# A change to a kernel

A Trainium2 kernel in Tile. Each change is traced through the code before it is run; then its result is given, and at the end why.

## The inputs

The reference program's inputs, by name, type and shape:

~~~text
L0_attn_x: float32 [4, 512, 128]
L0_attn_WQ: float32 [128, 128]
L0_attn_WK: float32 [128, 128]
L0_attn_WV: float32 [128, 128]
L0_attn_WO: float32 [128, 128]
L0_ffn_Wr: float32 [128, 8]
L0_ffn_W1: float32 [8, 128, 512]
L0_ffn_b1: float32 [8, 512]
L0_ffn_W2: float32 [8, 512, 128]
L0_ffn_b2: float32 [8, 128]
L1_attn_ln1_g: float32 [128]
L1_attn_ln1_b: float32 [128]
L1_attn_Wq: float32 [128, 1024]
L1_attn_bq: float32 [1024]
L1_attn_Wk: float32 [128, 1024]
L1_attn_bk: float32 [1024]
L1_attn_Wv: float32 [128, 1024]
L1_attn_bv: float32 [1024]
L1_attn_Wg: float32 [128, 1024]
L1_attn_bg: float32 [1024]
L1_attn_decay_logit: float32 [16]
L1_attn_Wo: float32 [1024, 128]
L1_attn_bo: float32 [128]
L1_attn_ln2_g: float32 [128]
L1_attn_ln2_b: float32 [128]
L1_attn_W1: float32 [128, 512]
L1_attn_b1: float32 [512]
L1_attn_W2: float32 [512, 128]
L1_attn_b2: float32 [128]
L1_ffn_w1_w: float32 [512, 128]
L1_ffn_w1_s: float32 [512]
L1_ffn_w2_w: float32 [512, 128]
L1_ffn_w2_s: float32 [512]
L1_ffn_h1_w: float32 [512, 512]
L1_ffn_h1_s: float32 [512]
L1_ffn_h2_w: float32 [512, 512]
L1_ffn_h2_s: float32 [512]
L1_ffn_w3_w: float32 [128, 512]
L1_ffn_w3_s: float32 [128]
~~~

## The kernel

This version passes the check below.

~~~python
import math
from contextlib import ExitStack
import concourse.bass as bass
import concourse.tile as tile
from concourse import mybir
from concourse.bass import ts
from concourse.masks import make_identity
from concourse._compat import with_exitstack
F32 = mybir.dt.float32
F32R = mybir.dt.float32r
I32 = mybir.dt.int32
BF16 = mybir.dt.bfloat16
AF = mybir.ActivationFunctionType
ALU = mybir.AluOpType
AX = mybir.AxisListType
PSUM = bass.MemoryType.PSUM
DRAM = bass.MemoryType.DRAM
P = 128
D = 128
NB = 4
S = 512
TB = S // P
NT = NB * TB
EPS = 1e-5
NEG = -1e30
H0, DK, HP, NG = 16, 8, 32, 4
RS, RZ, RM = 32, 33, 35
E, F, FC = 8, 512, 4
CAP = max(1, int(NB * S * 1.25 / E))
NCC = 8
SCALE1 = 64 ** -0.5
@with_exitstack
def block_kernel(ctx: ExitStack, tc: tile.TileContext, i: dict, out: bass.AP):
    nc = tc.nc
    const = ctx.enter_context(tc.tile_pool(name="const", bufs=1))
    state = ctx.enter_context(tc.tile_pool(name="state", bufs=1))
    wpool = ctx.enter_context(tc.tile_pool(name="wpool", bufs=1))
    small = ctx.enter_context(tc.tile_pool(name="small", bufs=4))
    work = ctx.enter_context(ExitStack())
    ypool = work.enter_context(tc.tile_pool(name="ypool", bufs=2))
    att = work.enter_context(tc.tile_pool(name="att", bufs=2))
    stk = work.enter_context(tc.tile_pool(name="stk", bufs=1))
    ew = work.enter_context(tc.tile_pool(name="ew", bufs=3))
    rt = work.enter_context(tc.tile_pool(name="rt", bufs=1))
    scr = work.enter_context(tc.tile_pool(name="scr", bufs=NB, space=DRAM))
    ps_s = work.enter_context(tc.tile_pool(name="ps_s", bufs=2, space=PSUM))
    ps_o = work.enter_context(tc.tile_pool(name="ps_o", bufs=1, space=PSUM))
    ps_d = work.enter_context(tc.tile_pool(name="ps_d", bufs=2, space=PSUM))
    def mm(*args, **kwargs):
        return tc.keep_in_program_order(nc.tensor.matmul(*args, **kwargs))
    def transpose(dst, src):
        tc.keep_in_program_order(nc.tensor.transpose(dst, src, ident))
    class Turn:
        tile = ps_d.tile
    turn = Turn()
    def bank(name, tag="pt", shape=(P, S)):
        return ps_d.tile(list(shape), F32, tag=tag, name=name, bufs=2 if tag == "pt" else 1)
    def load(pool, name, src, shape, queue=nc.sync):
        t = pool.tile(shape, F32, name=f"w_{name}", tag=f"w_{name}")
        queue.dma_start(t, src)
        return t
    def blk(t, b):
        return t[:, ts(b, TB), :]
    def tiles(t):
        return t.rearrange("p (t q) -> p t q", q=P)
    xs = state.tile([P, NT, D], F32, name="xs")
    x_v = i["x"].rearrange("(n p) d -> p n d", p=P)
    nc.sync.dma_start(blk(xs, 0), blk(x_v, 0))
    wq, wk, wv, wo0 = (load(const, n, i[n], [P, D], nc.scalar) for n in ("WQ", "WK", "WV", "WO"))
    mhalf = const.tile([P, TB], F32, name="mhalf")
    nc.gpsimd.memset(mhalf, -0.5)
    ident = const.tile([P, P], F32, name="ident")
    make_identity(nc, ident)
    identb = const.tile([P, P], BF16, name="identb")
    make_identity(nc, identb)
    mask_q = const.tile([P, 2, P], BF16, name="mask_q")
    nc.gpsimd.memset(mask_q, 0.0)
    nc.gpsimd.affine_select(
        out=mask_q, in_=mask_q, compare_op=ALU.is_ge, fill=NEG, base=0,
        pattern=[[0, 2], [-1, P]], channel_multiplier=1,
    )
    def layernorm(src, dst):
        st = small.tile([P, TB, 6], F32, tag="ln_st", name="ln_st")
        mv = small.tile([P, TB, 2], F32, tag="ln_mv", name="ln_mv")
        ve = small.tile([P, TB], F32, tag="ln_ve", name="ln_ve")
        rs = small.tile([P, TB], F32, tag="ln_rs", name="ln_rs")
        for t in range(TB):
            nc.vector.bn_stats(st[:, t, :], src[:, t, :])
        for t in range(TB):
            nc.vector.bn_aggr(mv[:, t, :], st[:, t, :])
        nc.vector.tensor_scalar(ve, mv[:, :, 1], EPS, None, ALU.add)
        nc.gpsimd.tensor_tensor(rs, ve, mhalf, ALU.pow)
        for t in range(TB):
            nc.vector.tensor_scalar(
                dst[:, t, :], src[:, t, :], mv[:, t, 0:1], rs[:, t : t + 1],
                ALU.subtract, ALU.mult,
            )
    def flip(src):
        pt = turn.tile([P, TB, P], F32, tag="pt", name="pt")
        for t in range(TB):
            transpose(pt[:, t, :], src[:, t, :])
        return pt
    def flat(pt):
        return pt.rearrange("p t q -> p (t q)")
    def normed(src):
        y = ypool.tile([P, TB, D], F32, tag="y", name="y")
        layernorm(src, y)
        return y
    def turned(y, gain=None, shift=None):
        yT = ypool.tile([P, S], F32, tag="yT", name="yT", bufs=3)
        if gain is None:
            nc.scalar.copy(yT, flat(flip(y)))
        else:
            nc.scalar.activation(yT, flat(flip(y)), AF.Identity, bias=shift, scale=gain)
        return yT
    def run(stage):
        for _ in stage:
            pass
    def weave(main, side, share=1.0):
        ahead, behind = 0.0, 0.0
        for took in main:
            ahead += took
            while side is not None and behind < ahead:
                took = next(side, None)
                if took is None:
                    side = None
                else:
                    behind += took * share
        if side is not None:
            run(side)
    def chain(*stages):
        for stage in stages:
            yield from stage
    scale0 = 1.0 / math.sqrt(DK)
    qs = [stk.tile([P, 2, S], F32R, name=f"qs{g}") for g in range(NG)]
    ks = [stk.tile([P, 2, S], F32R, name=f"ks{g}") for g in range(NG)]
    vs = stk.tile([P, TB, H0, HP], F32, name="vs")
    def project(b):
        y = normed(blk(xs, b))
        yield 5.0
        yT = turned(y)
        yield 1.5
        pqk = ps_s.tile([P, 2, S], F32, tag="s", name="pqk")
        mm(pqk[:, 0, :], lhsT=wq, rhs=yT, start=True, stop=True)
        yield 0.9
        mm(pqk[:, 1, :], lhsT=wk, rhs=yT, start=True, stop=True)
        hl = att.tile([P, 2, 2, S], F32R, tag="hl", name="hl", bufs=1)
        rows = []
        for x, n in enumerate("qk"):
            nc.scalar.copy(hl[:, x, 0, :], pqk[:, x, :])
            nc.vector.tensor_tensor(hl[:, x, 1, :], pqk[:, x, :], hl[:, x, 0, :], ALU.subtract)
            d = scr.tile([P, 2, 2, S], F32, tag=f"rows_{n}", name=f"rows_{n}")
            for half in range(2):
                nc.sync.dma_start(
                    d[:, half] if n == "q" else d[:, :, half],
                    hl[:, x, half].bitcast(F32).unsqueeze(1).to_broadcast([P, 2, S]),
                )
            rows.append(d.rearrange("(n h d) a b s -> h (d a b) n s", h=2, d=DK))
        for g in range(NG):
            for dst, src in ((qs[g], rows[0]), (ks[g], rows[1])):
                for h2 in range(2):
                    nc.sync.dma_start(
                        dst[64 * h2 : 64 * h2 + RS].bitcast(F32), src[h2, :, 2 * g : 2 * g + 2]
                    )
        yield 0.9
        pv = turn.tile([P, TB, D], F32, tag="pt", name="pv")
        for t in range(TB):
            mm(pv[:, t, :], lhsT=yT[:, ts(t, P)], rhs=wv, start=True, stop=True)
        nc.vector.tensor_copy(vs[:, :, :, 0:DK], pv.rearrange("p t (h d) -> p t h d", d=DK))
        yield 1.0
    def score(rows, lhs, rhs, t, pairs, lo, hi):
        n = hi - lo
        ps = ps_s.tile([P, 2, S], F32, tag="s", name="s")
        v = ps[:, :, : len(pairs) * n].rearrange("p j (i n) -> p j i n", n=n)
        for x, pr in enumerate(pairs):
            for j in range(2):
                r = slice(64 * j, 64 * j + rows)
                mm(v[:, j, x, :], lhsT=lhs[r, pr, ts(t, P)], rhs=rhs[r, pr, lo:hi],
                   start=(x == 0), stop=False, skip_group_check=True)
        return v
    def maxima(g):
        mx = att.tile([P, TB, 2, 2], F32, tag="mx", name="mx")
        for t, pairs in ((0, (0, 1)), (1, (0, 1)), (2, (0,)), (2, (1,)), (3, (0,)), (3, (1,))):
            v = score(RZ, qs[g], ks[g], t, pairs, 0, (t + 1) * P)
            for j in range(2):
                mm(v[:, j, :, ts(t, P)], lhsT=identb, rhs=mask_q[:, : len(pairs), :],
                   start=False, stop=True, skip_group_check=True)
            nc.vector.tensor_reduce(
                mx[:, t, pairs[0] : pairs[-1] + 1, :].rearrange("p i j -> p j i"),
                v, AX.X, ALU.max, negate=True,
            )
            yield 1.0
        mh = att.tile([P, TB, 2, 2, 2], F32R, tag="mh", name="mh")
        nc.vector.tensor_copy(mh[..., 0], mx)
        nc.vector.tensor_tensor(mh[..., 1], mx, mh[..., 0], ALU.subtract)
        yield 1.0
        pm = turn.tile([8, TB, P], F32, tag="pt", name="pm")
        for t in range(TB):
            transpose(pm[:, t, :], mh[:, t].rearrange("p i j x -> p (i j x)").bitcast(F32))
        mT = att.tile([8, S], F32R, tag="mT", name="mT")
        nc.scalar.copy(mT, pm.rearrange("r t q -> r (t q)"))
        for pr in range(2):
            for j in range(2):
                h = 2 * pr + j
                nc.sync.dma_start(
                    qs[g][64 * j + RZ : 64 * j + RM, pr, :].bitcast(F32),
                    mT[2 * h : 2 * h + 2, :].bitcast(F32),
                )
        yield 0.5
    class Weights:
        def __init__(self, big):
            self.big, self.late = big, None
            self.o = att.tile([P, TB, D], F32, tag="o", name="o", bufs=1)
        def group(self, g):
            po = ps_o.tile([P, S], F32, tag="po", name="po")
            exs = {}
            def unit(t, pairs):
                ps = score(RM, ks[g], qs[g], t, pairs, t * P, S)
                nq = S - t * P
                ex = self.big.tile([P, 2, S], F32, tag="ex", name="ex", bufs=4)
                e = ex[:, :, : len(pairs) * nq].rearrange("p j (i n) -> p j i n", n=nq)
                nc.scalar.activation(e, ps, AF.Exp, scale=scale0)
                nc.gpsimd.affine_select(
                    out=e[..., 0:P], in_=e[..., 0:P], compare_op=ALU.is_ge, fill=0.0, base=0,
                    pattern=[[0, 2], [0, len(pairs)], [1, P]], channel_multiplier=-1,
                )
                for x, pr in enumerate(pairs):
                    exs[t, pr] = e[:, :, x, :]
            def values(t):
                for pr in range(2):
                    for j in range(2):
                        h = 2 * pr + j
                        mm(po[ts(h, HP), t * P :], lhsT=vs[:, t, NG * g + h, :],
                           rhs=exs[t, pr][:, j, :], start=(t == 0), stop=(t == TB - 1))
            def finish():
                values(TB - 1)
                oT = att.tile([P, S], F32, tag="oT", name="oT", bufs=1)
                nc.scalar.copy(oT, po)
                yield 1.5
                pt = flip(tiles(oT)).rearrange("p t (h r) -> p t h r", r=HP)
                rd = small.tile([P, TB, NG], F32, tag="rd", name="rd")
                nc.vector.reciprocal(rd, pt[:, :, :, DK])
                nc.vector.tensor_tensor(
                    self.o[:, :, ts(g, HP)].rearrange("p t (h d) -> p t h d", d=DK),
                    pt[:, :, :, 0:DK],
                    rd.unsqueeze(3).to_broadcast([P, TB, NG, DK]),
                    ALU.mult,
                )
                yield 0.5
            plan = ((0, (0,)), (0, (1,)), (1, (0,)), (1, (1,)), (2, (0, 1)), (3, (0, 1)))
            for u, (t, pairs) in enumerate(plan):
                unit(t, pairs)
                yield 0.5
                if u == 0 and self.late is not None:
                    yield from self.late
                if u in (2, 4, 5):
                    values({2: 0, 4: 1, 5: 2}[u])
                    yield 1.0
            self.late = finish()
        def output(self, b):
            if self.late is not None:
                yield from self.late
            yield 1.0
            ot = att.tile([P, S], F32, tag="ot", name="ot", bufs=1)
            nc.scalar.copy(ot, flat(flip(self.o)))
            yield 1.0
            pa = turn.tile([P, TB, D], F32, tag="pt", name="pa")
            for t in range(TB):
                mm(pa[:, t, :], lhsT=ot[:, ts(t, P)], rhs=wo0, start=True, stop=True)
            nc.vector.tensor_tensor(blk(xs, b), blk(xs, b), pa, ALU.add)
            yield 1.0
    yTs, wTs, wds = {}, {}, {}
    taken = rt.tile([P, 2 * E], F32, name="taken")
    def route(b):
        y = normed(blk(xs, b))
        yield 5.0
        yT = yTs[b] = turned(y)
        yield 1.0
        pl = turn.tile([P, TB, E], F32, tag="pt", name="pl")
        for t in range(TB):
            mm(pl[:, t, :], lhsT=yT[:, ts(t, P)], rhs=wr, start=True, stop=True)
        def wide(t, n=E):
            return t.unsqueeze(2).to_broadcast([P, t.shape[1], n])
        revb = rev.unsqueeze(1).to_broadcast([P, TB, E])
        m = rt.tile([P, TB], F32, name="rt_m", tag="rt_m")
        nc.vector.tensor_reduce(m, pl, AX.X, ALU.max)
        pb = rt.tile([P, TB, E], F32, name="rt_p", tag="rt_p")
        nc.vector.tensor_tensor(pb, pl, wide(m), ALU.subtract)
        nc.scalar.activation(pb, pb, AF.Exp)
        sm = rt.tile([P, TB], F32, name="rt_s", tag="rt_s")
        nc.vector.tensor_reduce(sm, pb, AX.X, ALU.add)
        nc.vector.reciprocal(sm, sm)
        nc.vector.tensor_tensor(pb, pb, wide(sm), ALU.mult)
        oh = rt.tile([P, TB, 2, E], F32, name="rt_oh", tag="rt_oh")
        tv = rt.tile([P, TB, 2], F32, name="rt_tv", tag="rt_tv")
        eq = rt.tile([P, TB, E], F32, name="rt_eq", tag="rt_eq")
        for k in range(2):
            nc.vector.tensor_reduce(tv[:, :, k], pb, AX.X, ALU.max)
            nc.vector.tensor_tensor(eq, pb, wide(tv[:, :, k]), ALU.is_equal)
            nc.vector.tensor_tensor(eq, eq, revb, ALU.mult)
            first = rt.tile([P, TB], F32, name=f"rt_first{k}", tag=f"rt_first{k}")
            nc.vector.tensor_reduce(first, eq, AX.X, ALU.max)
            nc.vector.tensor_tensor(oh[:, :, k, :], revb, wide(first), ALU.is_equal)
            if k == 0:
                nc.vector.scalar_tensor_tensor(pb, oh[:, :, k, :], -2.0, pb, ALU.mult, ALU.add)
        den = rt.tile([P, TB], F32, name="rt_den", tag="rt_den")
        nc.vector.tensor_reduce(den, tv, AX.X, ALU.add)
        nc.vector.reciprocal(den, den)
        nc.vector.tensor_tensor(tv, tv, wide(den, 2), ALU.mult)
        ohf = oh.rearrange("p n k e -> p n (k e)")
        pre = rt.tile([P, TB + 1, 2 * E], F32, name="rt_pre", tag="rt_pre")
        if b == 0:
            nc.vector.memset(taken, 0.0)
        nc.vector.memset(pre[:, 0, :], 0.0)
        for t in range(TB):
            nc.vector.tensor_tensor(pre[:, t + 1, :], pre[:, t, :], ohf[:, t, :], ALU.add)
        yield 9.0
        pr = bank("pr", shape=(P, TB + 1, 2 * E))
        mm(pr[:, 0:TB, :], lhsT=upper, rhs=ohf, start=True, stop=False)
        mm(pr[:, 0:TB, :], lhsT=ones, rhs=pre[:, 0:TB, :], start=False, stop=True)
        mm(pr[:, TB, :], lhsT=ones, rhs=pre[:, TB, :], start=True, stop=True)
        rank = rt.tile([P, TB, 2 * E], F32, name="rt_rank", tag="rt_rank")
        nc.vector.tensor_tensor(
            rank, pr[:, 0:TB, :], taken.unsqueeze(1).to_broadcast([P, TB, 2 * E]), ALU.add
        )
        nc.vector.tensor_tensor(taken, taken, pr[:, TB, :], ALU.add)
        wk2 = rt.tile([P, TB * 2, E], F32, name="rt_wk", tag="rt_wk")
        nc.vector.scalar_tensor_tensor(
            wk2.rearrange("p n e -> p (n e)"), rank.rearrange("p n k -> p (n k)"), CAP + 0.5,
            ohf.rearrange("p n k -> p (n k)"), ALU.is_le, ALU.mult,
        )
        nc.vector.tensor_tensor(wk2, wk2, wide(tv.rearrange("p n k -> p (n k)")), ALU.mult)
        w = rt.tile([P, TB, E], F32, name="rt_w", tag="rt_w")
        w4 = wk2.rearrange("p (n k) e -> p n k e", k=2)
        nc.vector.tensor_tensor(w, w4[:, :, 0, :], w4[:, :, 1, :], ALU.add)
        yield 3.0
        pw = turn.tile([E, TB, P], F32, tag="pt", name="pw")
        for t in range(TB):
            transpose(pw[:, t, :], w[:, t, :])
        wT = wTs[b] = rt.tile([E, S], F32, name="wT", tag="wT", bufs=2)
        nc.scalar.copy(wT, pw.rearrange("e t q -> e (t q)"))
        wd = wds[b] = scr.tile([E, S], F32, tag="wd", name="wd")
        nc.sync.dma_start(wd, wT)
        yield 1.0
    ews = {}
    def fetch(n):
        if n < NB * E and n not in ews:
            e = n % E
            w1 = ew.tile([P, F], F32, tag="ew1", name="ew1")
            nc.sync.dma_start(w1, i["E1"][e])
            w2 = ew.tile([P, FC, D], F32, tag="ew2", name="ew2")
            nc.sync.dma_start(w2, i["E2"][e].rearrange("(c p) d -> p c d", p=P))
            ews[n] = (w1, w2)
    def experts(b, moe):
        acc = moe.tile([P, S], F32, tag="acc", name="acc", bufs=1)
        late = None
        def second(e, hT, w2, wb):
            py = bank("py", "sum")
            for c in range(FC):
                mm(py, lhsT=w2[:, c, :], rhs=hT[c], start=(c == 0), stop=(c == FC - 1))
                yield 0.86
            yw = moe.tile([P, S], F32, tag="yw", name="yw")
            nc.vector.tensor_tensor(yw, py, wb, ALU.mult)
            nc.gpsimd.tensor_tensor(acc, acc, yw, ALU.add)
        for e in range(E):
            n = b * E + e
            fetch(n)
            w1, w2 = ews.pop(n)
            wb = moe.tile([P, S], F32, tag="wb", name="wb", bufs=3)
            nc.sync.dma_start(wb, wds[b][e : e + 1, :].to_broadcast([P, S]))
            fetch(n + 1)
            fetch(n + 2)
            hT = []
            for c in range(FC):
                ph = bank("ph")
                mm(ph, lhsT=w1[:, ts(c, P)], rhs=yTs[b], start=True, stop=True)
                h = moe.tile([P, S], F32, tag="hT", name="hT", bufs=8)
                nc.scalar.activation(h, ph, AF.Gelu, bias=mb1[:, e * FC + c : e * FC + c + 1])
                hT.append(h)
                yield 0.86
            if late is None:
                pb2 = bank("pb2")
                mm(pb2, lhsT=mb2, rhs=wTs[b], start=True, stop=True)
                nc.vector.tensor_copy(acc, pb2)
                yield 0.86
            else:
                yield from second(*late)
            late = (e, hT, w2, wb)
        yield from second(*late)
        yield 2.0
        nc.vector.tensor_tensor(blk(xs, b), blk(xs, b), flip(tiles(acc)), ALU.add)
        yield 0.5
    xins = {}
    def recurrence(b, rec):
        def channels(c):
            def proj(w):
                pp = bank("pp")
                mm(pp, lhsT=w[:, ts(c, P)], rhs=yT, start=True, stop=True)
                return pp
            def col(t):
                return t[:, c : c + 1]
            pk = proj(lk)
            yield 0.86
            k = rec.tile([P, S], F32, tag="k", name="k")
            nc.scalar.activation(k, pk, AF.Identity, bias=col(bk))
            pv = proj(lv)
            kv = rec.tile([P, S], F32, tag="kv", name="kv")
            nc.vector.scalar_tensor_tensor(kv, pv, col(bv), k, ALU.add, ALU.mult)
            st = rec.tile([P, S], F32, tag="st", name="st")
            nc.vector.tensor_tensor_scan(
                st, col(dec).to_broadcast([P, S]), kv, 0.0, ALU.mult, ALU.add
            )
            yield 0.86
            pg = proj(lg)
            g = rec.tile([P, S], F32, tag="g", name="g")
            nc.scalar.activation(g, pg, AF.Tanh, bias=col(bgh), scale=0.5)
            yield 0.86
            pq = proj(lq)
            qst = rec.tile([P, S], F32, tag="qst", name="qst")
            nc.vector.scalar_tensor_tensor(qst, pq, col(bq), st, ALU.add, ALU.mult)
            oc = rec.tile([P, S], F32, tag="oc", name="oc", bufs=3)
            nc.vector.scalar_tensor_tensor(oc, g, 1.0, qst, ALU.add, ALU.mult)
            yield 0.86
            late.append((c, oc))
        def output(c, oc):
            mm(por, lhsT=lo[:, c, :], rhs=oc, start=(c == 0), stop=(c == NCC - 1))
        xin = xins[b] = state.tile([P, TB, D], F32, tag="xin", name="xin", bufs=2)
        layernorm(blk(xs, b), xin)
        y = normed(xin)
        yield 8.0
        yT = turned(y, ln1g, ln1b)
        yield 1.0
        por = bank("por", "sum")
        late = []
        for c in range(NCC):
            yield from channels(c)
            if len(late) > 1:
                output(*late.pop(0))
                yield 0.86
        for x in late:
            yield 1.0
            output(*x)
        oT = rec.tile([P, S], F32, tag="oT1", name="oT1", bufs=1)
        nc.scalar.activation(oT, por, AF.Identity, bias=bo, scale=SCALE1 / 2)
        yield 2.0
        nc.vector.tensor_tensor(xin, xin, flip(tiles(oT)), ALU.add)
        yield 0.5
    def feed(b, ff):
        xin = xins.pop(b)
        y = normed(xin)
        yield 5.0
        hT = turned(y, ln2g, ln2b)
        yield 1.0
        f = []
        for c in range(FC):
            pf = bank("pf")
            mm(pf, lhsT=fw1[:, ts(c, P)], rhs=hT, start=True, stop=True)
            x = ff.tile([P, S], F32, tag="h", name="f", bufs=4)
            nc.scalar.activation(x, pf, AF.Gelu, bias=fb1[:, c : c + 1])
            f.append(x)
            yield 0.86
        nc.gpsimd.tensor_tensor(blk(xs, b), blk(xs, b), xin, ALU.add)
        py = bank("pff", "sum")
        for c in range(FC):
            mm(py, lhsT=fw2[:, c, :], rhs=f[c], start=(c == 0), stop=(c == FC - 1))
            yield 0.86
        fo = ff.tile([P, S], F32, tag="h", name="fo", bufs=4)
        nc.scalar.activation(fo, py, AF.Identity, bias=fb2)
        yield 2.0
        nc.vector.tensor_tensor(blk(xs, b), blk(xs, b), flip(tiles(fo)), ALU.add)
        yield 0.5
    out_v = out.rearrange("b (t p) d -> p b t d", p=P)
    def ternary(b, tern):
        def halves(src, hi, lo, c):
            nc.vector.tensor_copy(hi, src)
            eng = nc.gpsimd if c % 2 == 0 else nc.vector
            eng.tensor_tensor(lo, src, hi, ALU.subtract)
        def pair(tag, bufs):
            return [tern.tile([P, S], F32R, tag=f"{tag}{x}", name=f"{tag}{x}", bufs=bufs) for x in "hl"]
        def mm2(ps, w, xs2, start, stop):
            for n, x in enumerate(xs2):
                mm(ps, lhsT=w, rhs=x, start=start and n == 0, stop=stop and n == 1)
        y = normed(blk(xs, b))
        yield 5.0
        pt = flat(flip(y))
        yT = pair("yT", 1)
        nc.scalar.copy(yT[0], pt)
        nc.vector.tensor_tensor(yT[1], pt, yT[0], ALU.subtract)
        yield 2.0
        src = []
        for c in range(FC):
            pa = bank("pa1")
            mm2(pa, rw["w1_w"][:, 0, ts(c, P)], yT, True, True)
            a = tern.tile([P, S], F32, tag="a", name="a")
            nc.scalar.activation(a, pa, AF.Silu, scale=s1[:, c : c + 1])
            yield 0.5
            pb = bank("pb1")
            mm2(pb, rw["w2_w"][:, 0, ts(c, P)], yT, True, True)
            h = tern.tile([P, S], F32, tag="h", name="h", bufs=4)
            nc.vector.scalar_tensor_tensor(h, pb, s2[:, c : c + 1], a, ALU.mult, ALU.mult)
            p = pair("hh", 8)
            halves(h, p[0], p[1], c)
            src.append(p)
            yield 0.5
        for w, s in ((rw["h1_w"], sh1), (rw["h2_w"], sh2)):
            yield 1.5
            dst = []
            for o in range(FC):
                ph = bank("ph1")
                for c in range(FC):
                    mm2(ph, w[:, c, ts(o, P)], src[c], c == 0, c == FC - 1)
                    yield 0.46
                h = tern.tile([P, S], F32, tag="h", name="h", bufs=4)
                nc.scalar.activation(h, ph, AF.Gelu, scale=s[:, o : o + 1])
                p = pair("hh", 8)
                halves(h, p[0], p[1], o)
                dst.append(p)
            src = dst
        yield 1.5
        py = bank("py3", "sum")
        for c in range(FC):
            mm2(py, rw["w3_w"][:, c, :], src[c], c == 0, c == FC - 1)
            yield 0.46
        yo = tern.tile([P, S], F32, tag="h", name="yo", bufs=4)
        nc.vector.tensor_scalar(yo, py, w3s, None, ALU.mult)
        yield 1.5
        res = tern.tile([P, TB, D], F32, tag="h", name="res", bufs=4)
        nc.vector.tensor_tensor(res, blk(xs, b), flip(tiles(yo)), ALU.add)
        nc.sync.dma_start(out_v[:, b], res)
    tern_w = {
        n: i[n].rearrange("(c p) o -> p c o", p=P) for n in ("w1_w", "w2_w", "h1_w", "h2_w", "w3_w")
    }
    rw = {n: wpool.tile(list(v.shape), F32R, name=f"r_{n}", tag=f"r_{n}") for n, v in tern_w.items()}
    odd = const.tile([P, len(rw)], F32, name="odd")
    wide_weights = const.tile([1, 1], I32, name="wide_weights")
    def round_weights(pool):
        for n, (key, v) in enumerate(tern_w.items()):
            w = pool.tile(list(v.shape), F32, tag="stage", name="stage", bufs=1)
            nc.sync.dma_start(w, v)
            yield 3.0
            nc.gpsimd.tensor_copy(rw[key], w)
            nc.gpsimd.tensor_tensor(w, w, rw[key], ALU.subtract)
            nc.vector.tensor_reduce(
                odd[:, n : n + 1], w, AX.XY, ALU.max, apply_absolute_value=True
            )
            yield 3.0
        any_odd = const.tile([P, 1], F32, name="any_odd")
        nc.vector.tensor_reduce(any_odd, odd, AX.X, ALU.max)
        nc.vector.tensor_scalar(any_odd, any_odd, 0.0, None, ALU.not_equal)
        n_odd = turn.tile([P, 1], F32, tag="pt", name="n_odd")
        mm(n_odd, lhsT=ones, rhs=any_odd, start=True, stop=True)
        nc.vector.tensor_copy(wide_weights, n_odd[0:1, :])
        yield 0.5
    def phase():
        return tc.tile_pool(name="phase", bufs=2, side="right", reuse_waits="tile")
    for g in range(NG):
        nc.gpsimd.memset(qs[g].bitcast(F32), 0.0)
        (nc.gpsimd if g else nc.vector).memset(ks[g].bitcast(F32), 1.0)
        if g == 0:
            nc.gpsimd.memset(vs, 0.0)
            nc.gpsimd.memset(vs[:, :, :, DK : DK + 1], 1.0)
    run(project(0))
    for b in range(1, NB):
        nc.sync.dma_start(blk(xs, b), blk(x_v, b))
    upper = const.tile([P, P], F32, name="upper")
    nc.gpsimd.memset(upper, 1.0)
    nc.gpsimd.affine_select(
        out=upper, in_=upper, compare_op=ALU.is_ge, fill=0.0, base=0,
        pattern=[[1, P]], channel_multiplier=-1,
    )
    ones = const.tile([P, P], F32, name="ones")
    nc.gpsimd.memset(ones, 1.0)
    rev = const.tile([P, E], F32, name="rev")
    for e in range(E):
        nc.gpsimd.memset(rev[:, e : e + 1], float(E - e))
    wr = load(wpool, "wr", i["Wr"], [P, E])
    mb1 = load(wpool, "mb1", i["eb1"], [P, E * FC])
    mb2 = load(wpool, "mb2", i["eb2"], [E, D])
    fetch(0)
    fetch(1)
    with phase() as big:
        second = Weights(big)
        run(maxima(0))
        run(maxima(1))
        for g in range(NG):
            if g + 2 < NG:
                weave(second.group(g), maxima(g + 2))
            else:
                run(second.group(g))
        ln1g, ln1b, ln2g, ln2b, bo, fb2, w3s = (
            load(wpool, n, i[n], [P, 1]) for n in ("ln1_g", "ln1_b", "ln2_g", "ln2_b", "bo", "b2", "w3_s")
        )
        lk, lv, lg, lq = (load(wpool, "l" + n, i["W" + n], [P, NCC * P]) for n in "kvgq")
        bq, bk, bv, bg = (load(wpool, "b" + n, i["b" + n], [P, NCC]) for n in "qkvg")
        lo = load(wpool, "lo", i["Wo"].rearrange("(c p) d -> p c d", p=P), [P, NCC, D])
        dec = wpool.tile([P, NCC], F32, name="dec")
        dl_v = i["decay_logit"].rearrange("(c t) -> t c", t=2)
        for t in range(2):
            nc.sync.dma_start(dec[ts(t, 64), :], dl_v[t : t + 1, :].to_broadcast([64, NCC]))
        fw1 = load(wpool, "fw1", i["W1"], [P, F])
        fw2 = load(wpool, "fw2", i["W2"].rearrange("(c p) d -> p c d", p=P), [P, FC, D])
        fb1 = load(wpool, "fb1", i["b1"], [P, FC])
        s1, s2, sh1, sh2 = (load(wpool, n, i[n], [P, FC]) for n in ("w1_s", "w2_s", "h1_s", "h2_s"))
        run(second.output(0))
        weave(route(0), project(1))
        nc.scalar.activation(dec, dec, AF.Tanh, scale=0.5)
        nc.vector.tensor_scalar(dec, dec, 1.0, 0.5, ALU.add, ALU.mult)
        bgh = wpool.tile([P, NCC], F32, name="bgh")
        nc.vector.tensor_scalar(bgh, bg, 0.5, None, ALU.mult)
    for b in range(NB):
        more = b + 1 < NB
        with phase() as big:
            side = [maxima(g) for g in range(NG)] if more else []
            if b == 0:
                side = [round_weights(big)] + side
            weave(experts(b, big), chain(*side), 1.4)
        with phase() as big:
            if more:
                second = Weights(big)
            weave(recurrence(b, big), chain(*(second.group(g) for g in range(NG))) if more else None)
        with phase() as big:
            side = []
            if more:
                side = [second.output(b + 1), route(b + 1)]
            if b + 2 < NB:
                side.append(project(b + 2))
            weave(chain(feed(b, big), ternary(b, big)), chain(*side))
    work.close()
    general = nc.values_load(wide_weights[0:1, 0:1], min_val=0, max_val=P)
    with tc.If(general > 0), tc.tile_pool(name="gen", bufs=1) as gen, tc.tile_pool(
        name="ps_n", bufs=2, space=PSUM
    ) as ps_n:
        turn.tile = ps_n.tile
        def full(src, w, nc_in, o, tag):
            ph = ps_n.tile([P, S], F32, tag=tag, name=tag)
            for c in range(nc_in):
                mm(ph, lhsT=w[:, c, ts(o, P)], rhs=src[:, c, :], start=(c == 0), stop=(c == nc_in - 1))
            return ph
        gw = {}
        for n, v in tern_w.items():
            gw[n] = gen.tile(list(v.shape), F32, tag=f"g_{n}", name=f"g_{n}")
            nc.sync.dma_start(gw[n], v)
        for b in range(NB):
            yT = gen.tile([P, 1, S], F32, tag="g_y", name="g_y")
            y = gen.tile([P, TB, D], F32, tag="g_yt", name="g_yt")
            layernorm(blk(xs, b), y)
            nc.scalar.copy(yT[:, 0, :], flip(y).rearrange("p t q -> p (t q)"))
            h = gen.tile([P, FC, S], F32, tag="g_h0", name="g_h0")
            a = gen.tile([P, S], F32, tag="g_a", name="g_a")
            for c in range(FC):
                pa = full(yT, gw["w1_w"], 1, c, "g_pa")
                pb = full(yT, gw["w2_w"], 1, c, "g_pb")
                nc.scalar.activation(a, pa, AF.Silu, scale=s1[:, c : c + 1])
                nc.vector.scalar_tensor_tensor(
                    h[:, c, :], pb, s2[:, c : c + 1], a, ALU.mult, ALU.mult
                )
            for w, s, tag in ((gw["h1_w"], sh1, "g_h1"), (gw["h2_w"], sh2, "g_h2")):
                nxt = gen.tile([P, FC, S], F32, tag=tag, name=tag)
                for o in range(FC):
                    ph = full(h, w, FC, o, "g_pa")
                    nc.scalar.activation(nxt[:, o, :], ph, AF.Gelu, scale=s[:, o : o + 1])
                h = nxt
            py = full(h, gw["w3_w"], FC, 0, "g_pb")
            yo = gen.tile([P, S], F32, tag="g_yo", name="g_yo")
            nc.vector.tensor_scalar(yo, py, w3s, None, ALU.mult)
            res = gen.tile([P, TB, D], F32, tag="g_res", name="g_res")
            nc.vector.tensor_tensor(res, blk(xs, b), flip(tiles(yo)), ALU.add)
            nc.sync.dma_start(out_v[:, b], res)
def _columns(v):
    return v.reshape(-1, P).T
def kernel(**inputs):
    import numpy as _np
    import concourse.bacc as _bacc
    import concourse.tile as _tile
    from concourse import mybir as _mybir
    from concourse.bass_utils import run_bass_kernel_spmd as _run
    a0 = {k[8:]: _np.asarray(v) for k, v in inputs.items() if k.startswith("L0_attn_")}
    f0 = {k[7:]: _np.asarray(v) for k, v in inputs.items() if k.startswith("L0_ffn_")}
    a1 = {k[8:]: _np.asarray(v) for k, v in inputs.items() if k.startswith("L1_attn_")}
    f1 = {k[7:]: _np.asarray(v) for k, v in inputs.items() if k.startswith("L1_ffn_")}
    laid = {"x": a0["x"].reshape(NB * S, D)}
    laid |= {n: a0[n] for n in ("WQ", "WK", "WV", "WO")}
    laid |= {"Wr": f0["Wr"], "E1": f0["W1"], "E2": f0["W2"], "eb1": _columns(f0["b1"]), "eb2": f0["b2"]}
    laid |= {n: a1[n] for n in ("Wq", "Wk", "Wv", "Wg", "Wo", "W1", "W2", "decay_logit")}
    laid |= {n: _columns(a1[n]) for n in ("ln1_g", "ln1_b", "ln2_g", "ln2_b", "bq", "bk", "bv", "bg", "bo", "b1", "b2")}
    laid |= {n: f1[n].T for n in ("w1_w", "w2_w", "h1_w", "h2_w", "w3_w")}
    laid |= {n: _columns(f1[n]) for n in ("w1_s", "w2_s", "h1_s", "h2_s", "w3_s")}
    nc = _bacc.Bacc("TRN2", target_bir_lowering=False, num_devices=1)
    arrays, args = {}, {}
    for name, v in laid.items():
        v = _np.ascontiguousarray(v)
        arrays[f"in_{name}_dram"] = v
        args[name] = nc.dram_tensor(
            f"in_{name}_dram", v.shape, _mybir.dt.from_np(v.dtype), kind="ExternalInput"
        ).ap()
    out = nc.dram_tensor("out_0_dram", (NB, S, D), F32, kind="ExternalOutput").ap()
    with _tile.TileContext(nc) as tc:
        block_kernel(tc, args, out)
    r = _run(nc, [arrays], core_ids=[0])
    return r.results[0]["out_0_dram"]
~~~

## The check

Each version is built for the chip and then run in the instruction-level simulator with its race detector on. The run must end, and the outputs must be finite and agree with the reference within bounds. A version can fail by a data race, a semaphore race, a deadlock, NaN or inf, wrong values, a read of memory that it has not written, or a refusal by the build. The simulator fills memory that was never written with NaN and refuses most reads of bytes that still belong to an earlier tile. Tile gives a tile its slot at its first write; tiles of one tag take their slots in the order in which the code first writes them, while other ready work may be reordered; a deadlock over slots is found when the kernel is built.

## Change 1, to the kernel above

~~~diff
--- before.py
+++ after.py
@@ -24,7 +24,6 @@
 EPS = 1e-5
 NEG = -1e30
 H0, DK, HP, NG = 16, 8, 32, 4
-RS, RZ, RM = 32, 33, 35
 E, F, FC = 8, 512, 4
 CAP = max(1, int(NB * S * 1.25 / E))
 NCC = 8
@@ -73,11 +72,11 @@
     make_identity(nc, ident)
     identb = const.tile([P, P], BF16, name="identb")
     make_identity(nc, identb)
-    mask_q = const.tile([P, 2, P], BF16, name="mask_q")
+    mask_q = const.tile([P, P], BF16, name="mask_q")
     nc.gpsimd.memset(mask_q, 0.0)
     nc.gpsimd.affine_select(
         out=mask_q, in_=mask_q, compare_op=ALU.is_ge, fill=NEG, base=0,
-        pattern=[[0, 2], [-1, P]], channel_multiplier=1,
+        pattern=[[-1, P]], channel_multiplier=1,
     )
     def layernorm(src, dst):
         st = small.tile([P, TB, 6], F32, tag="ln_st", name="ln_st")
@@ -116,26 +115,25 @@
     def run(stage):
         for _ in stage:
             pass
-    def weave(main, side, share=1.0):
-        ahead, behind = 0.0, 0.0
-        for took in main:
-            ahead += took
-            while side is not None and behind < ahead:
-                took = next(side, None)
-                if took is None:
-                    side = None
-                else:
-                    behind += took * share
-        if side is not None:
-            run(side)
+    def weave(*streams):
+        live = [[0.0, n, stage, stretch] for n, (stage, stretch) in enumerate(streams)]
+        while live:
+            first = min(live, key=lambda x: x[:2])
+            took = next(first[2], None)
+            if took is None:
+                live.remove(first)
+            else:
+                first[0] += took * first[3]
     def chain(*stages):
         for stage in stages:
             yield from stage
     scale0 = 1.0 / math.sqrt(DK)
-    qs = [stk.tile([P, 2, S], F32R, name=f"qs{g}") for g in range(NG)]
-    ks = [stk.tile([P, 2, S], F32R, name=f"ks{g}") for g in range(NG)]
+    qs = [stk.tile([P, S], F32R, name=f"qs{g}") for g in range(NG)]
+    ks = [stk.tile([P, S], F32R, name=f"ks{g}") for g in range(NG)]
+    mhs = [stk.tile([P, TB, NG, HP], F32R, name=f"mh{x}") for x in range(2)]
+    spread = stk.tile([P, P], F32R, name="spread")
     vs = stk.tile([P, TB, H0, HP], F32, name="vs")
-    def project(b):
+    def project(b, big):
         y = normed(blk(xs, b))
         yield 5.0
         yT = turned(y)
@@ -144,7 +142,7 @@
         mm(pqk[:, 0, :], lhsT=wq, rhs=yT, start=True, stop=True)
         yield 0.9
         mm(pqk[:, 1, :], lhsT=wk, rhs=yT, start=True, stop=True)
-        hl = att.tile([P, 2, 2, S], F32R, tag="hl", name="hl", bufs=1)
+        hl = big.tile([P, 2, 2, S], F32R, tag="hl", name="hl", bufs=1)
         rows = []
         for x, n in enumerate("qk"):
             nc.scalar.copy(hl[:, x, 0, :], pqk[:, x, :])
@@ -155,58 +153,56 @@
                     d[:, half] if n == "q" else d[:, :, half],
                     hl[:, x, half].bitcast(F32).unsqueeze(1).to_broadcast([P, 2, S]),
                 )
-            rows.append(d.rearrange("(n h d) a b s -> h (d a b) n s", h=2, d=DK))
+            rows.append(d.rearrange("(g h) a b s -> g (h a b) s", g=NG))
         for g in range(NG):
-            for dst, src in ((qs[g], rows[0]), (ks[g], rows[1])):
-                for h2 in range(2):
-                    nc.sync.dma_start(
-                        dst[64 * h2 : 64 * h2 + RS].bitcast(F32), src[h2, :, 2 * g : 2 * g + 2]
-                    )
+            nc.sync.dma_start(qs[g].bitcast(F32), rows[0][g])
+            nc.sync.dma_start(ks[g].bitcast(F32), rows[1][g])
         yield 0.9
         pv = turn.tile([P, TB, D], F32, tag="pt", name="pv")
         for t in range(TB):
             mm(pv[:, t, :], lhsT=yT[:, ts(t, P)], rhs=wv, start=True, stop=True)
         nc.vector.tensor_copy(vs[:, :, :, 0:DK], pv.rearrange("p t (h d) -> p t h d", d=DK))
         yield 1.0
-    def score(rows, lhs, rhs, t, pairs, lo, hi):
-        n = hi - lo
-        ps = ps_s.tile([P, 2, S], F32, tag="s", name="s")
-        v = ps[:, :, : len(pairs) * n].rearrange("p j (i n) -> p j i n", n=n)
-        for x, pr in enumerate(pairs):
-            for j in range(2):
-                r = slice(64 * j, 64 * j + rows)
-                mm(v[:, j, x, :], lhsT=lhs[r, pr, ts(t, P)], rhs=rhs[r, pr, lo:hi],
-                   start=(x == 0), stop=False, skip_group_check=True)
-        return v
+    def quad():
+        return [ps_s.tile([P, 2, S], F32, tag="s", name="s") for _ in range(2)]
+    def product(quad, lhs, rhs, lo, hi, at, start=False):
+        for h in range(NG):
+            mm(quad[h // 2][:, h % 2, at : at + hi - lo], lhsT=lhs[ts(h, HP), :],
+               rhs=rhs[ts(h, HP), lo:hi], start=start, stop=False, skip_group_check=True)
     def maxima(g):
-        mx = att.tile([P, TB, 2, 2], F32, tag="mx", name="mx")
-        for t, pairs in ((0, (0, 1)), (1, (0, 1)), (2, (0,)), (2, (1,)), (3, (0,)), (3, (1,))):
-            v = score(RZ, qs[g], ks[g], t, pairs, 0, (t + 1) * P)
-            for j in range(2):
-                mm(v[:, j, :, ts(t, P)], lhsT=identb, rhs=mask_q[:, : len(pairs), :],
-                   start=False, stop=True, skip_group_check=True)
-            nc.vector.tensor_reduce(
-                mx[:, t, pairs[0] : pairs[-1] + 1, :].rearrange("p i j -> p j i"),
-                v, AX.X, ALU.max, negate=True,
-            )
-            yield 1.0
-        mh = att.tile([P, TB, 2, 2, 2], F32R, tag="mh", name="mh")
+        mx = att.tile([P, TB, NG], F32, tag="mx", name="mx")
+        for part in ((3,), (2,), (1, 0)):
+            pq = quad()
+            at = 0
+            for t in part:
+                product(pq, qs[g][:, ts(t, P)], ks[g], 0, (t + 1) * P, at, start=(at == 0))
+                at += (t + 1) * P
+            at = 0
+            for t in part:
+                for h in range(NG):
+                    mm(pq[h // 2][:, h % 2, at + t * P : at + (t + 1) * P], lhsT=identb, rhs=mask_q,
+                       start=False, stop=True, skip_group_check=True)
+                at += (t + 1) * P
+            at = 0
+            for t in part:
+                for pr in range(2):
+                    nc.vector.tensor_reduce(
+                        mx[:, t, ts(pr, 2)], pq[pr][:, :, at : at + (t + 1) * P], AX.X, ALU.max,
+                        negate=True,
+                    )
+                at += (t + 1) * P
+            yield 1.6
+        mh = mhs[g % 2]
         nc.vector.tensor_copy(mh[..., 0], mx)
         nc.vector.tensor_tensor(mh[..., 1], mx, mh[..., 0], ALU.subtract)
         yield 1.0
-        pm = turn.tile([8, TB, P], F32, tag="pt", name="pm")
-        for t in range(TB):
-            transpose(pm[:, t, :], mh[:, t].rearrange("p i j x -> p (i j x)").bitcast(F32))
-        mT = att.tile([8, S], F32R, tag="mT", name="mT")
-        nc.scalar.copy(mT, pm.rearrange("r t q -> r (t q)"))
-        for pr in range(2):
-            for j in range(2):
-                h = 2 * pr + j
-                nc.sync.dma_start(
-                    qs[g][64 * j + RZ : 64 * j + RM, pr, :].bitcast(F32),
-                    mT[2 * h : 2 * h + 2, :].bitcast(F32),
-                )
+        pm = turn.tile([P, TB, P], F32, tag="pt", name="pm")
+        for t in range(TB):
+            transpose(pm[:, t, :], mh[:, t].rearrange("p h r -> p (h r)").bitcast(F32))
+        mT = mTs[g] = att.tile([P, S], F32R, tag="mT", name="mT", bufs=NG)
+        nc.scalar.copy(mT, flat(pm))
         yield 0.5
+    mTs = {}
     class Weights:
         def __init__(self, big):
             self.big, self.late = big, None
@@ -214,29 +210,37 @@
         def group(self, g):
             po = ps_o.tile([P, S], F32, tag="po", name="po")
             exs = {}
-            def unit(t, pairs):
-                ps = score(RM, ks[g], qs[g], t, pairs, t * P, S)
-                nq = S - t * P
-                ex = self.big.tile([P, 2, S], F32, tag="ex", name="ex", bufs=4)
-                e = ex[:, :, : len(pairs) * nq].rearrange("p j (i n) -> p j i n", n=nq)
-                nc.scalar.activation(e, ps, AF.Exp, scale=scale0)
-                nc.gpsimd.affine_select(
-                    out=e[..., 0:P], in_=e[..., 0:P], compare_op=ALU.is_ge, fill=0.0, base=0,
-                    pattern=[[0, 2], [0, len(pairs)], [1, P]], channel_multiplier=-1,
-                )
-                for x, pr in enumerate(pairs):
-                    exs[t, pr] = e[:, :, x, :]
+            def unit(part):
+                pq = quad()
+                at = 0
+                for t in part:
+                    product(pq, ks[g][:, ts(t, P)], qs[g], t * P, S, at, start=(at == 0))
+                    product(pq, spread, mTs[g], t * P, S, at)
+                    at += S - t * P
+                for pr in range(2):
+                    ex = self.big.tile([P, 2, S], F32, tag="ex", name="ex", bufs=4)
+                    nc.scalar.activation(ex[:, :, :at], pq[pr][:, :, :at], AF.Exp, scale=scale0)
+                    step = S - part[0] * P
+                    e = ex.rearrange("p j (i n) -> p j i n", n=step if len(part) > 1 else S)
+                    e = e[:, :, : len(part), 0:P]
+                    nc.gpsimd.affine_select(
+                        out=e, in_=e, compare_op=ALU.is_ge, fill=0.0, base=0,
+                        pattern=[[0, 2], [0, len(part)], [1, P]], channel_multiplier=-1,
+                    )
+                    at = 0
+                    for t in part:
+                        exs[t, pr] = ex[:, :, at : at + S - t * P]
+                        at += S - t * P
             def values(t):
-                for pr in range(2):
-                    for j in range(2):
-                        h = 2 * pr + j
-                        mm(po[ts(h, HP), t * P :], lhsT=vs[:, t, NG * g + h, :],
-                           rhs=exs[t, pr][:, j, :], start=(t == 0), stop=(t == TB - 1))
+                for h in range(NG):
+                    mm(po[ts(h, HP), t * P :], lhsT=vs[:, t, NG * g + h, :],
+                       rhs=exs[t, h // 2][:, h % 2, :], start=(t == 0), stop=(t == TB - 1))
             def finish():
-                values(TB - 1)
+                values(2)
+                values(3)
                 oT = att.tile([P, S], F32, tag="oT", name="oT", bufs=1)
                 nc.scalar.copy(oT, po)
-                yield 1.5
+                yield 2.0
                 pt = flip(tiles(oT)).rearrange("p t (h r) -> p t h r", r=HP)
                 rd = small.tile([P, TB, NG], F32, tag="rd", name="rd")
                 nc.vector.reciprocal(rd, pt[:, :, :, DK])
@@ -247,15 +251,18 @@
                     ALU.mult,
                 )
                 yield 0.5
-            plan = ((0, (0,)), (0, (1,)), (1, (0,)), (1, (1,)), (2, (0, 1)), (3, (0, 1)))
-            for u, (t, pairs) in enumerate(plan):
-                unit(t, pairs)
-                yield 0.5
-                if u == 0 and self.late is not None:
-                    yield from self.late
-                if u in (2, 4, 5):
-                    values({2: 0, 4: 1, 5: 2}[u])
-                    yield 1.0
+            unit((0,))
+            yield 1.0
+            if self.late is not None:
+                yield from self.late
+            unit((1,))
+            yield 1.0
+            values(0)
+            yield 1.5
+            unit((2, 3))
+            yield 1.0
+            values(1)
+            yield 1.2
             self.late = finish()
         def output(self, b):
             if self.late is not None:
@@ -366,7 +373,7 @@
             n = b * E + e
             fetch(n)
             w1, w2 = ews.pop(n)
-            wb = moe.tile([P, S], F32, tag="wb", name="wb", bufs=3)
+            wb = moe.tile([P, S], F32, tag="wb", name="wb", bufs=2)
             nc.sync.dma_start(wb, wds[b][e : e + 1, :].to_broadcast([P, S]))
             fetch(n + 1)
             fetch(n + 2)
@@ -374,7 +381,7 @@
             for c in range(FC):
                 ph = bank("ph")
                 mm(ph, lhsT=w1[:, ts(c, P)], rhs=yTs[b], start=True, stop=True)
-                h = moe.tile([P, S], F32, tag="hT", name="hT", bufs=8)
+                h = moe.tile([P, S], F32, tag="hT", name="hT", bufs=6)
                 nc.scalar.activation(h, ph, AF.Gelu, bias=mb1[:, e * FC + c : e * FC + c + 1])
                 hT.append(h)
                 yield 0.86
@@ -492,12 +499,13 @@
             pa = bank("pa1")
             mm2(pa, rw["w1_w"][:, 0, ts(c, P)], yT, True, True)
             a = tern.tile([P, S], F32, tag="a", name="a")
-            nc.scalar.activation(a, pa, AF.Silu, scale=s1[:, c : c + 1])
+            nc.scalar.activation(a, pa, AF.Tanh, scale=s1h[:, c : c + 1])
+            nc.vector.scalar_tensor_tensor(a, a, 1.0, pa, ALU.add, ALU.mult)
             yield 0.5
             pb = bank("pb1")
             mm2(pb, rw["w2_w"][:, 0, ts(c, P)], yT, True, True)
             h = tern.tile([P, S], F32, tag="h", name="h", bufs=4)
-            nc.vector.scalar_tensor_tensor(h, pb, s2[:, c : c + 1], a, ALU.mult, ALU.mult)
+            nc.vector.scalar_tensor_tensor(h, pb, s12[:, c : c + 1], a, ALU.mult, ALU.mult)
             p = pair("hh", 8)
             halves(h, p[0], p[1], c)
             src.append(p)
@@ -553,13 +561,15 @@
         yield 0.5
     def phase():
         return tc.tile_pool(name="phase", bufs=2, side="right", reuse_waits="tile")
-    for g in range(NG):
-        nc.gpsimd.memset(qs[g].bitcast(F32), 0.0)
-        (nc.gpsimd if g else nc.vector).memset(ks[g].bitcast(F32), 1.0)
-        if g == 0:
-            nc.gpsimd.memset(vs, 0.0)
-            nc.gpsimd.memset(vs[:, :, :, DK : DK + 1], 1.0)
-    run(project(0))
+    nc.gpsimd.memset(spread.bitcast(F32), 0.0)
+    for h in range(NG):
+        nc.gpsimd.memset(spread[HP * h : HP * h + 2].bitcast(F32), 1.0)
+    for mh in mhs:
+        nc.vector.memset(mh.bitcast(F32), 0.0)
+    nc.gpsimd.memset(vs, 0.0)
+    nc.gpsimd.memset(vs[:, :, :, DK : DK + 1], 1.0)
+    with phase() as big:
+        run(project(0, big))
     for b in range(1, NB):
         nc.sync.dma_start(blk(xs, b), blk(x_v, b))
     upper = const.tile([P, P], F32, name="upper")
@@ -584,7 +594,7 @@
         run(maxima(1))
         for g in range(NG):
             if g + 2 < NG:
-                weave(second.group(g), maxima(g + 2))
+                weave((second.group(g), 1.0), (maxima(g + 2), 1.0))
             else:
                 run(second.group(g))
         ln1g, ln1b, ln2g, ln2b, bo, fb2, w3s = (
@@ -601,30 +611,38 @@
         fw2 = load(wpool, "fw2", i["W2"].rearrange("(c p) d -> p c d", p=P), [P, FC, D])
         fb1 = load(wpool, "fb1", i["b1"], [P, FC])
         s1, s2, sh1, sh2 = (load(wpool, n, i[n], [P, FC]) for n in ("w1_s", "w2_s", "h1_s", "h2_s"))
-        run(second.output(0))
-        weave(route(0), project(1))
+        weave((chain(second.output(0), route(0)), 1.0), (project(1, big), 1.0))
         nc.scalar.activation(dec, dec, AF.Tanh, scale=0.5)
         nc.vector.tensor_scalar(dec, dec, 1.0, 0.5, ALU.add, ALU.mult)
         bgh = wpool.tile([P, NCC], F32, name="bgh")
         nc.vector.tensor_scalar(bgh, bg, 0.5, None, ALU.mult)
-    for b in range(NB):
-        more = b + 1 < NB
+        s1h = wpool.tile([P, FC], F32, name="s1h")
+        nc.vector.tensor_scalar(s1h, s1, 0.5, None, ALU.mult)
+        s12 = wpool.tile([P, FC], F32, name="s12")
+        nc.vector.tensor_tensor(s12, s1h, s2, ALU.mult)
+    for b in range(NB + 1):
         with phase() as big:
-            side = [maxima(g) for g in range(NG)] if more else []
-            if b == 0:
-                side = [round_weights(big)] + side
-            weave(experts(b, big), chain(*side), 1.4)
+            streams = []
+            if b < NB:
+                streams.append((experts(b, big), 1.0))
+            if b > 0:
+                streams.append((chain(feed(b - 1, big), ternary(b - 1, big)), 1.2))
+            else:
+                streams.append((round_weights(big), 1.2))
+            if b + 1 < NB:
+                streams.append((chain(*(maxima(g) for g in range(NG))), 2.0))
+            weave(*streams)
+        if b == NB:
+            break
         with phase() as big:
-            if more:
+            streams = [(recurrence(b, big), 1.0)]
+            if b + 1 < NB:
                 second = Weights(big)
-            weave(recurrence(b, big), chain(*(second.group(g) for g in range(NG))) if more else None)
-        with phase() as big:
-            side = []
-            if more:
-                side = [second.output(b + 1), route(b + 1)]
-            if b + 2 < NB:
-                side.append(project(b + 2))
-            weave(chain(feed(b, big), ternary(b, big)), chain(*side))
+                rest = [second.output(b + 1), route(b + 1)]
+                if b + 2 < NB:
+                    rest.append(project(b + 2, big))
+                streams.append((chain(*(second.group(g) for g in range(NG)), *rest), 0.8))
+            weave(*streams)
     work.close()
     general = nc.values_load(wide_weights[0:1, 0:1], min_val=0, max_val=P)
     with tc.If(general > 0), tc.tile_pool(name="gen", bufs=1) as gen, tc.tile_pool(
~~~

### Trace

**Step 1. The hunks, in order.**
- Constants: `RS, RZ, RM` are removed, and `mask_q` becomes `[P, P]`.
- `weave` becomes a merge of any number of streams by clock.
- `qs`/`ks` shrink to `[P, S]`. `mhs` (two tiles) and `spread` are new in `stk`. `hl` moves to `big`.
- `project` fills `qs`/`ks` with 32 rows per head.
- `score` becomes `quad`/`product`, taking both slots of tag `s`.
- `maxima` fills `mTs[g]` (tag `mT`, 4 slots). `Weights.group` is replanned.
- `experts`: `wb` goes from 3 to 2 slots, `hT` from 8 to 6.
- `ternary`: Silu becomes Tanh with `s1h`, `s12`.
- Set-up: memsets of `spread`, `mhs` and `vs`.
- Main loop: `feed(b-1)`/`ternary(b-1)` now run beside `experts(b)` and `maxima`. `output`/`route`/`project` run beside `recurrence`.

**Step 2. Operands of the attention part.** `rows[0][g]` flattens `(h a b)` to 4·8·2·2 = 128 rows, matching `[P, S]`. q puts hi/lo on axis b and k on axis a, so the 32 rows of a head give all four products. `spread` has ones in rows 32h and 32h+1, and `mT` holds the hi and lo of -max in those rows after the transpose of `mh`. Columns 2..31 of `mhs` were zeroed by `nc.vector.memset(mh.bitcast(F32), 0.0)`, so no unwritten byte enters the transpose.

**Step 3. Accumulation flags in a quad.** For part `(1, 0)`, t=1 takes columns 0..255 with `start=True` and t=0 takes 256..383 with `start=False`. Does the second region meet stale data? The first matmul clears written-bits over its whole bank and quadrants, as the Trainium skill's PSUM page states, so columns 256..383 are overwritten. Each `[:, h % 2]` is its own 2 KiB bank. Four heads take four banks, so row tiles do not share one.

**Step 4. Ternary algebra.** silu(z) = (z/2)(1 + tanh(z/2)) with z = s1·pa. The code forms (tanh + 1)·pa and multiplies by `s12` = s1·s2/2, giving the same value. The added instruction has one PSUM input, `pa`. `s1h` and `s12` are written before the loop.

**Step 5. Space.** Bytes per partition, padded to 32: const 4256, state 12288, wpool 48416, small 1024, ypool 10240, att 14464, stk 29184, ew 12288, rt 5824; sum 137984. The widest phase holds experts 2048+4096+4096+12288 = 22528 and feed/ternary 8192+4096+4096+32768 = 49152. The total is 209664 against about 212,800 (about 208 KiB). It fits by about 3,100 bytes on these figures. PSUM: `s` 4 banks, `po` 1, `pt` 2, `sum` 1, which is 8.

**Step 6. Which PSUM tiles stay open over yields?** `mm` and `transpose` are wrapped in `tc.keep_in_program_order`, so the TensorE stream follows the code's emission order. `sum` has one slot, used by `py` of `experts`, `pff`, `py3` and `por` of `recurrence`. `pt` has two. Experts and feed formerly ran in different phases, so the merged order must be computed.

**Step 7. Clock of `experts`, from 0.** Every yield is 0.86. Step k starts at 0.86k. Expert 0 takes steps 0..3 and `pb2` step 4. Expert 1's `ph` matmuls are steps 5..8 (4.30, 5.16, 6.02, 6.88), and `second(e0)` is steps 9..12, starting at 7.74.

**Step 8. Is six `hT` slots enough by itself?** Expert 0 holds four and expert 1's c=0 and c=1 take the other two. The activation for c=2 needs expert 0's `hT[0]`, which is freed only by `mm(py, lhsT=w2[:, c, :], rhs=hT[c]` in step 9. Until then `ph` c=2 and `ph` c=3 both stay unread in the two `pt` slots. With nothing between steps 8 and 9 this resolves, because step 9's matmul uses `sum`.

**Step 9. Does another stream take `pt` between 6.88 and 7.74?** In the b=0 phase, `maxima` reaches `pm` at 11.6, 24.2, 36.8 and 49.4, and `n_odd` comes at 36.0. The blocked gaps are 6.88–7.74, 13.76–14.62, and so on every 6.88 (34.40–35.26, 41.28–42.14, 48.16–49.02). None is hit.

In the b=1 phase, `feed(0)` has factor 1.2: `normed` at 0, `turned` at 6.0, `pf` c=0 at 7.2. That lies between 6.88 and 7.74. Emission order on TensorE is therefore `ph` c=2 (6.02), `ph` c=3 (6.88), `pf` (7.2), `second(e0)` c=0 (7.74).

**Step 10. Follow it.** `pf` needs a `pt` slot. Both belong to `ph` c=2 and c=3, whose Gelu activations read them. Activation c=2 needs an `hT` slot, and `hT` tiles are first written in code order, so c=3 cannot overtake it. The free slot must come from the `second(e0)` matmul, which stands behind `pf` in the kept order. The cycle is `pf` → `ph` c=2's release → its activation → `hT[0]`'s release → `second(e0)` c=0 → `pf`. Other engines can reorder, but no member of the cycle has another source.

**Step 11. The `sum` tag.** `pff` runs its matmuls at 11.328..14.424. Expert `py` is read at 11.18 and next written at 14.62, so there is no cycle there: the `fo` read, emitted at 15.456, is not a TensorE instruction and depends only on earlier matmuls.

For `py3`: ternary starts at 18.456; flip 24.456; gated pairs 26.856 to 31.656; layers from 33.456 and 44.088; `py3` c=0 at 54.72. `second(e7)` is steps 61..64: 52.46, 53.32, 54.18, 55.04. So `py3` c=0 is emitted between c=2 and c=3 of the open `py`. With one `sum` slot, `py3` waits for a tile whose last matmul stands behind it. This is a second, independent cycle in the same phase.

**Step 12. Weighing.** The attention rewrite, the algebra and the space hold. The two cycles in the b=1 phase follow from the yields, the slot counts and the kept matmul order, and depend on no timing at run time. The `pt`/`hT` cycle is met first. The forecast is a deadlock over slots, found when the kernel is built.

Verdict before the run: it deadlocks (chance of passing: 6 in 100).

### Result

The version deadlocked.

~~~text
DeadlockException: Deadlock detected!
Tile ew2_2310 (needed by I-2311, InstDMACopy from kernel.py::359) is waiting for a slot of tag 'ew2' (without tag= or offset=, a tile's tag is its name) of pool 'ew' (bufs=3); all of that tag's slots are held by ew2_1406, ew2_1470, ew2_2241.
Tile rt_pre_5048 (needed by I-5049, InstMemset from kernel.py::321) is waiting for a slot of tag 'rt_pre' (without tag= or offset=, a tile's tag is its name) of pool 'rt' (bufs=1); all of that tag's slots are held by rt_pre_3574.
Tile wb_2383 (needed by I-2384, InstDMACopy from kernel.py::377) is waiting for a slot of tag 'wb' (without tag= or offset=, a tile's tag is its name) of pool 'phase' (bufs=2); all of that tag's slots are held by wb_2237, wb_2306.
Tile hT_2329 (needed by I-2330, InstActivation from kernel.py::385) is waiting for a slot of tag 'hT' (without tag= or offset=, a tile's tag is its name) of pool 'phase' (bufs=6); all of that tag's slots are held by hT_2245, hT_2281, hT_2285, hT_2289, hT_2314, hT_2318.
Tile pf_2357 (needed by I-2358, InstMatmult from kernel.py::49) is waiting for a slot of tag 'pt' of pool 'ps_d' (bufs=2); all of that tag's slots are held by ph_2327, ph_2353.
Tile ew1_2461 (needed by I-2462, InstDMACopy from kernel.py::357) is waiting for a slot of tag 'ew1' (without tag= or offset=, a tile's tag is its name) of pool 'ew' (bufs=3); all of that tag's slots are held by ew1_2239, ew1_2308, ew1_2385.
If the tiles on a line above must be live at the same time, raise bufs= for their tag or give some of them another tag.
  line 715, in kernel: with _tile.TileContext(nc) as tc:
~~~

## Trying a fix

Steps 8 to 10 already found this fault: `pf_2357` waits for a `pt` slot while `ph_2327` and `ph_2353` hold both, and `hT_2329` waits behind six held `hT` tiles. The repair must emit the releasing matmuls earlier. For Step 11's overlap in `sum`, `py3` is to get another bank.

~~~diff
--- before.py
+++ after.py
@@ -380,4 +380,6 @@
             hT = []
             for c in range(FC):
+                if c == 2 and late is not None:
+                    yield from second(*late)
                 ph = bank("ph")
                 mm(ph, lhsT=w1[:, ts(c, P)], rhs=yTs[b], start=True, stop=True)
@@ -391,6 +393,4 @@
                 nc.vector.tensor_copy(acc, pb2)
                 yield 0.86
-            else:
-                yield from second(*late)
             late = (e, hT, w2, wb)
         yield from second(*late)
@@ -468,5 +468,5 @@
             yield 0.86
         nc.gpsimd.tensor_tensor(blk(xs, b), blk(xs, b), xin, ALU.add)
-        py = bank("pff", "sum")
+        py = ps_o.tile([P, S], F32, tag="po", name="pff")
         for c in range(FC):
             mm(py, lhsT=fw2[:, c, :], rhs=f[c], start=(c == 0), stop=(c == FC - 1))
@@ -526,5 +526,5 @@
             src = dst
         yield 1.5
-        py = bank("py3", "sum")
+        py = ps_o.tile([P, S], F32, tag="po", name="py3")
         for c in range(FC):
             mm2(py, rw["w3_w"][:, c, :], src[c], c == 0, c == FC - 1)
~~~

Before `ph` c=2 is emitted, `second` has emitted all reads of the previous expert's four `hT` tiles, so six slots suffice whatever stream follows. `pff` and `py3` use `po`, idle in that phase, while `sum` belongs to the experts. No SBUF or PSUM is added. The fetch of `ew2` for n + 2 still waits for `second`, but nothing before `second` needs it. The remaining risk is a fault in the rewritten attention that the deadlock hid. Chance of passing: 84 in 100.

The patched version passed the check.

The pass confirms that the patched version builds and checks clean; it was not run on a chip. The patch cures the fault. It gives up the earlier emission of `ph` c=2 and c=3 ahead of `second`, and every stream stays merged. "must emit the releasing matmuls earlier" is too strong: a seventh `hT` slot, 2048 bytes of the about 3,100 spare, is another place to mend, untried. No run tested the `po` hunks alone.

## Why change 1 failed

`keep_in_program_order` fixes the matmul order, and Tile reuses a slot after its tile's last use. So the matmul that frees a blocked reader's output slot must not stand behind one that waits for that reader's input slot. Before the change, `hT` had eight slots, enough for two experts, and `feed` ran in another phase.

A like rule covers `sum`: an open tile's last matmul must not stand behind one that waits for that tile's slot. In the new order `second` of expert 1 would begin at 12.90, inside `pff`'s matmuls (11.328 to 14.424), so by count `pff` too needs a bank other than `py`'s.

On a chip. The build stops while the instructions are being ordered, so no program exists and nothing reaches a chip.

The trace in hindsight. The forecast of a deadlock was right, and Steps 7 to 10 decided it.

Step 2 is false in "q puts hi/lo on axis b and k on axis a": `d[:, half] if n == "q" else d[:, :, half]` puts q's on a and k's on b. All four products still arise.

Step 5's sum of 209664 bytes recounts correctly.

Step 7's "Every yield is 0.86" leaves out the closing `yield 2.0` and `yield 0.5` of `experts`; they come after every step it counts, so its clocks stand.

Step 11's second cycle recounts correctly (54.72 between 54.18 and 55.04), but no run showed it, since the failing build names no wait on `sum`. The patched version lacks it: `pff` and `py3` take the `po` bank, which no other stream of that phase uses.

To carry over. When generator streams that share PSUM slots are merged, or a tag's `bufs` is cut, compute the emission order on the in-order engine. Check whether a new tile of the shared tag falls between a blocked reader's input and the instruction that would free its output slot. After moving matmuls, compute the order again for every tile left open over a yield.
